# A change to a kernel

A Trainium2 kernel in Tile for eight cores. Each change is traced through the code before it is run; then its result is given, and at the end why.

## The inputs

From the reference program:

~~~python
kernel_name = 'mk_seq_preln_d1_jaxref_r8_a8c573'
_drawn_inputs = setup_float32
def setup_float32(seed: int=0):
    np.random.seed(seed)
    _w = jnp.asarray
    def _L0_attn_setup():
        import jax, jax.numpy as jnp
        import numpy as np
        B, T, E, H = (2, 256, 128, 16)
        D = E // H
        key = jax.random.key(0)
        k = jax.random.split(key, 6)
        return {'x': jax.random.normal(k[0], (B, T, E), dtype=jnp.float32), 'w_att_val': jax.random.normal(k[1], (H, D, D), dtype=jnp.float32) * (6.0 / D) ** 0.5, 'wv_w': jax.random.normal(k[2], (E, E), dtype=jnp.float32) * E ** (-0.5), 'wv_b': jnp.zeros((E,), dtype=jnp.float32), 'out_w': jax.random.normal(k[3], (E, E), dtype=jnp.float32) * E ** (-0.5), 'out_b': jnp.zeros((E,), dtype=jnp.float32)}
    _L0_attn_in = _L0_attn_setup()
    def _L0_ffn_setup():
        import jax, jax.numpy as jnp
        import numpy as np
        B, T, C, E, K, CAP, H = (8, 256, 128, 8, 2, 512, 512)
        key = jax.random.key(0)
        ks = jax.random.split(key, 6)
        s = 0.02
        return {'x': jax.random.normal(ks[0], (B, T, C), jnp.float32), 'rw1': s * jax.random.normal(ks[1], (C, H), jnp.float32), 'rb1': jnp.zeros((H,), jnp.float32), 'rw2': s * jax.random.normal(ks[2], (H, E), jnp.float32), 'rb2': jnp.zeros((E,), jnp.float32), 'ew1': s * jax.random.normal(ks[3], (E, C, H), jnp.float32), 'eb1': jnp.zeros((E, H), jnp.float32), 'ew2': s * jax.random.normal(ks[4], (E, H, C), jnp.float32), 'eb2': jnp.zeros((E, C), jnp.float32)}
    _L0_ffn_in = _L0_ffn_setup()
    _d = {'L0_attn_x': _L0_attn_in['x'], 'L0_attn_w_att_val': _L0_attn_in['w_att_val'], 'L0_attn_wv_w': _L0_attn_in['wv_w'], 'L0_attn_wv_b': _L0_attn_in['wv_b'], 'L0_attn_out_w': _L0_attn_in['out_w'], 'L0_attn_out_b': _L0_attn_in['out_b'], 'L0_ffn_rw1': _L0_ffn_in['rw1'], 'L0_ffn_rb1': _L0_ffn_in['rb1'], 'L0_ffn_rw2': _L0_ffn_in['rw2'], 'L0_ffn_rb2': _L0_ffn_in['rb2'], 'L0_ffn_ew1': _L0_ffn_in['ew1'], 'L0_ffn_eb1': _L0_ffn_in['eb1'], 'L0_ffn_ew2': _L0_ffn_in['ew2'], 'L0_ffn_eb2': _L0_ffn_in['eb2']}
    _x0 = _d['L0_attn_x']
    _d['L0_attn_x'] = jax.random.normal(jax.random.fold_in(jax.random.key(0), 1), (8, 512, 128), dtype=_x0.dtype)
    del _x0
    return _d
def setup_float32(seed=0):
    import zlib
    import numpy as np
    out = dict(_drawn_inputs(seed))
    spreads = {'L0_attn_wv_b': (0.0, 0.1),
     'L0_attn_out_b': (0.0, 0.1),
     'L0_ffn_rb1': (0.0, 0.1),
     'L0_ffn_rb2': (0.0, 0.1),
     'L0_ffn_eb1': (0.0, 0.757),
     'L0_ffn_eb2': (0.0, 0.1)}
    factors = {'L0_ffn_ew1': 2.693}
    for name, (base, spread) in spreads.items():
        noise = np.random.default_rng([zlib.crc32(name.encode()), seed]).standard_normal(out[name].shape)
        drawn = base * np.exp(spread * noise) if base else spread * noise
        out[name] = jnp.asarray(drawn.astype(out[name].dtype))
    for name, factor in factors.items():
        out[name] = (out[name] * factor).astype(out[name].dtype)
    return out
def setup_inputs():
    return {k: jnp.asarray(v).astype(jnp.bfloat16) for k, v in setup_float32(0).items()}
~~~

## The kernel

This version passes the check below.

~~~python
import numpy as np
import ml_dtypes
import concourse.bass as bass
import concourse.tile as tile
from concourse import mybir
from concourse.replica_groups import get_dma_mask_from_physical
from concourse.libnrt import CoreAddress, logical_to_physical_core_id
BF = mybir.dt.bfloat16
F32 = mybir.dt.float32
AF = mybir.ActivationFunctionType
OP = mybir.AluOpType
PSUM = bass.MemoryType.PSUM
def input_shard_spec():
    return {"L0_attn_x": (("core_a", "core_b", "hbm"), None, None)}
def kernel(tc, ins, outs):
    nc = tc.nc
    out = outs[0]
    x_d = ins["L0_attn_x"]
    NCH, NH, D, E, NE, HID = 4, 16, 8, 128, 8, 512
    cmat = np.zeros((128, 256), np.float32)
    cmat[:, 0:128] = np.eye(128)
    cmat[:, 128:256] = np.triu(np.ones((128, 128)), 1)
    cmat_d = nc.inline_tensor(cmat.astype(ml_dtypes.bfloat16), name="cmat")
    rk = np.zeros((8, 8, 128), np.float32)
    for p in range(8):
        rk[p, :p, :] = 1.0
    rk_d = nc.inline_tensor(rk, name="rankmask")
    SCALE = 1.0 / float(np.sqrt(8.0))
    groups = [list(range(8))]
    with (
        tc.tile_pool(name="const", bufs=1) as cp,
        tc.tile_pool(name="pp", bufs=8) as pp,
        tc.tile_pool(name="hp", bufs=4) as hp,
        tc.tile_pool(name="wk", bufs=2) as wk,
        tc.tile_pool(name="sc", bufs=5, space=PSUM) as scp,
        tc.tile_pool(name="zp", bufs=1, space=PSUM) as zp,
        tc.tile_pool(name="mp", bufs=1, space=PSUM) as mp,
        tc.tile_pool(name="op", bufs=1, space=PSUM) as op_,
    ):
        xt = cp.tile([128, NCH, E], BF, name="xt")
        cm = cp.tile([128, 256], BF, name="cm")
        wbd = cp.tile([128, 4, 128], BF, name="wbd")
        wvn = cp.tile([128, 128], BF, name="wvn")
        won = cp.tile([128, 128], BF, name="won")
        wvb = cp.tile([128, 1], BF, name="wvb")
        outb = cp.tile([1, 128], BF, name="outb")
        rb2b = cp.tile([128, NE], BF, name="rb2b")
        wraw = cp.tile([128, 9, HID], BF, name="wraw")
        wlast = cp.tile([128, 9, HID], BF, name="wlast")
        w1 = cp.tile([128, 9, HID], BF, name="w1")
        w2 = cp.tile([128, NE, 4, E], BF, name="w2")
        rw2 = cp.tile([128, 4, NE], BF, name="rw2")
        b2b = cp.tile([128, NE, E], BF, name="b2b")
        rmask = cp.tile([8, 128], F32, name="rmask")
        ident, tri = cm[:, 0:128], cm[:, 128:256]
        rw1_d, ew1_d = ins["L0_ffn_rw1"], ins["L0_ffn_ew1"]
        xpad = cp.tile([128, NCH, NH, 32], BF, name="xpad")
        nc.gpsimd.memset(wbd[:].bitcast(mybir.dt.uint32), 0)
        nc.gpsimd.memset(xpad[:].bitcast(mybir.dt.uint32), 0)
        nc.gpsimd.memset(xpad[:, :, :, 8:9], 1.0)
        nc.sync.dma_start(out=xt[:], in_=x_d.rearrange("b (p c) e -> p (b c) e", c=NCH))
        nc.scalar.dma_start(out=cm[:], in_=cmat_d[:])
        nc.scalar.dma_start(out=wvn[:], in_=ins["L0_attn_wv_w"][:, :])
        watt = ins["L0_attn_w_att_val"].rearrange("(g j) d e -> j d g e", j=4)
        for j in range(4):
            nc.sync.dma_start(out=wbd[32 * j:32 * j + 8, :, 32 * j:32 * j + 8], in_=watt[j])
        nc.sync.dma_start(out=won[:], in_=ins["L0_attn_out_w"][:, :])
        nc.sync.dma_start(out=wvb[:], in_=ins["L0_attn_wv_b"].rearrange("(p o) -> p o", o=1))
        nc.sync.dma_start(out=outb[:], in_=ins["L0_attn_out_b"].rearrange("(o e) -> o e", o=1))
        nc.sync.dma_start(out=wraw[:, 0, :], in_=rw1_d[:, :])
        nc.sync.dma_start(out=wlast[:, 0, :], in_=rw1_d[127:128, :].broadcast_to([128, HID]))
        nc.sync.dma_start(out=wraw[:, 1:9, :], in_=ew1_d.rearrange("e c h -> c e h"))
        nc.sync.dma_start(
            out=wlast[:, 1:9, :],
            in_=ew1_d[:, 127:128, :].rearrange("e c h -> c e h").broadcast_to([128, NE, HID]),
        )
        nc.sync.dma_start(out=rw2[:], in_=ins["L0_ffn_rw2"].rearrange("(j p) e -> p j e", p=128))
        nc.sync.dma_start(
            out=rb2b[:], in_=ins["L0_ffn_rb2"].rearrange("(o e) -> o e", o=1).broadcast_to([128, NE]))
        nc.sync.dma_start(out=w2[:], in_=ins["L0_ffn_ew2"].rearrange("e (j p) c -> p e j c", p=128))
        nc.sync.dma_start(
            out=b2b[:],
            in_=ins["L0_ffn_eb2"].rearrange("(o e) c -> o e c", o=1).broadcast_to([128, NE, E]),
        )
        pid = nc.sync.partition_id()
        nc.sync.dma_start(out=rmask[:], in_=rk_d[bass.ds(pid, 1)].rearrange("o r m -> (o r) m"))
        cnt_sb = cp.tile([1, 8], F32, name="cnt_sb")
        cnt_all = cp.tile([8, 8], F32, name="cnt_all")
        mine = [cp.tile([128, E], BF, name=f"mine{c}") for c in range(NCH)]
        fin = [cp.tile([128, 8, E], BF, name=f"fin{c}") for c in range(NCH)]
        dgs = [cp.tile([128, NE, 128], BF, name=f"dg{c}") for c in range(NCH)]
        ones_row = cp.tile([1, 128], BF, name="ones_row")
        ones_col = cp.tile([128, 1], BF, name="ones_col")
        eps = cp.tile([128, 1], F32, name="eps")
        vaug = cp.tile([128, NCH, NH, 9], BF, name="vaug")
        x2 = [cp.tile([128, 128], BF, name=f"x2_{i}") for i in range(2)]
        nc.vector.memset(eps[:], 1e-5)
        nc.vector.memset(ones_row[:], 1.0)
        nc.vector.memset(ones_col[:], 1.0)
        nc.gpsimd.memset(vaug[:, :, :, 8:9], 1.0)
        for i in range(2):
            nc.gpsimd.memset(x2[i][:, 127:128], 1.0)
        nc.scalar.preload_act_table_set("natural_log_exp_and_others")
        with tc.collective(replica_groups=groups, sems=5, shared_outs=[cnt_all[:]] + [f[:] for f in fin]) as cc, tc.manual_schedule():
            s_cnt, *s_fin = cc.sems
            st = wk.tile([128, NCH, 6], F32, name="st")
            mv = wk.tile([128, NCH, 2], F32, name="mv")
            for c in range(NCH):
                nc.vector.bn_stats(out=st[:, c, :], in_=xt[:, c, :])
            for c in range(NCH):
                nc.vector.bn_aggr(out=mv[:, c, :], in_=st[:, c, :])
            lnv = wk.tile([128, NCH], F32, name="lnv")
            rstd = wk.tile([128, NCH], F32, name="rstd")
            nc.scalar.activation(lnv[:], mv[:, :, 1], AF.Ln, bias=eps[:])
            nc.scalar.activation(rstd[:], lnv[:], AF.Exp, scale=-0.5)
            xn = cp.tile([128, NCH, E], BF, name="xn")
            for c in range(NCH):
                nc.vector.tensor_scalar(
                    out=xpad[:, c, :, 0:8], in0=xt[:, c, :].rearrange("p (h d) -> p h d", d=8),
                    scalar1=mv[:, c, 0:1], scalar2=rstd[:, c:c + 1], op0=OP.subtract, op1=OP.mult,
                )
            def norm_x(c):
                nc.vector.tensor_scalar(
                    out=xn[:, c, :], in0=xt[:, c, :], scalar1=mv[:, c, 0:1], scalar2=rstd[:, c:c + 1],
                    op0=OP.subtract, op1=OP.mult,
                )
            xg = cp.tile([128, 4, 512], BF, name="xg")
            xw = cp.tile([128, 4, 512], BF, name="xw")
            wvT = cp.tile([128, 128], BF, name="wvT")
            woT = cp.tile([128, 128], BF, name="woT")
            xT = cp.tile([128, 512], BF, name="xT")
            xres = cp.tile([128, NCH, E], F32, name="xres")
            cb = cp.tile([128, 128], F32, name="cb")
            x1 = cp.tile([128, NCH, E], F32, name="x1")
            x2T = cp.tile([128, NCH, 128], BF, name="x2T")
            yall = cp.tile([128, NCH, NE, E], BF, name="yall")
            mask = cp.tile([128, NCH, NE], BF, name="mask")
            gate = cp.tile([128, NCH, NE], F32, name="gate")
            ob = op_.tile([128, 512], F32, name="o")
            o_r = ob[:, 0:144].rearrange("p (h d) -> p h d", d=9)
            hop_a = ob[:, 144:208].bitcast(BF)
            hop_b = ob[:, 256:384]
            hop_c = ob[:, 384:392]
            def group_t(g, t):
                for c in range(NCH):
                    nc.tensor.transpose(t[:, 128 * c:128 * c + 128], xpad[:, c, 4 * g:4 * g + 4, :], ident)
                nc.vector.tensor_copy(out=xg[:, g, :], in_=t)
            def xw_chunk(c, g0, g1, pool, name, act):
                t = pool.tile([128, 4, 128], F32, name=name)
                for g in range(g0, g1):
                    nc.tensor.matmul(
                        t[:, g, :], lhsT=wbd[:, g, :], rhs=xg[:, g, 128 * c:128 * c + 128], start=True, stop=True)
                gs, cs = slice(g0, g1), slice(128 * c, 128 * c + 128)
                if act:
                    nc.scalar.activation(xw[:, gs, cs], t[:, gs, :], AF.Copy)
                else:
                    nc.vector.tensor_copy(out=xw[:, gs, cs], in_=t[:, gs, :])
            pss, pts = {}, {}
            def burst(p):
                c, g = divmod(p, 4)
                for j in range(4):
                    pss[4 * p + j] = scp.tile([128, 4, 128], F32, name="s")
                for js in ((0, 0), (1, 0), (2, 0), (0, 1), (1, 1), (2, 1), (0, 2), (1, 2), (2, 2), (3, 0),
                           (0, 3), (1, 3), (2, 3), (3, 1), (3, 2), (3, 3)):
                    j, s = js
                    nc.tensor.matmul(
                        pss[4 * p + j][:, s, :],
                        lhsT=xg[32 * j:32 * j + 32, g, 128 * s:128 * s + 128],
                        rhs=xw[32 * j:32 * j + 32, g, 128 * c:128 * c + 128],
                        start=True, stop=True,
                    )
            def expo(m):
                pt = pts[m] = pp.tile([128, 4, 128], BF, name="p")
                nc.scalar.activation(pt[:], pss.pop(m)[:], AF.Exp, scale=SCALE)
            def pv(m):
                h = m % 16
                pt = pts.pop(m)
                for s in range(4):
                    nc.tensor.matmul(
                        o_r[:, h, :], lhsT=pt[:, s, :], rhs=vaug[:, s, h, :], start=(s == 0), stop=(s == 3))
            def post(c):
                rz = wk.tile([128, NH, 1], F32, name="rz")
                nc.vector.reciprocal(out=rz[:], in_=o_r[:, :, 8:9])
                on = wk.tile([128, NH, 8], BF, name="on")
                nc.vector.tensor_tensor(out=on[:], in0=o_r[:, :, 0:8], in1=rz[:].broadcast_to([128, NH, 8]), op=OP.mult)
                yield
                nc.tensor.transpose(hop_a, on[:].rearrange("p h d -> p (h d)"), ident)
                oT = wk.tile([128, 128], BF, name="oT")
                nc.vector.tensor_copy(out=oT[:], in_=hop_a)
                yield
                nc.tensor.matmul(hop_b, lhsT=oT[:], rhs=woT[:], start=True, stop=True)
                nc.vector.tensor_tensor(out=x1[:, c, :], in0=hop_b, in1=xres[:, c, :], op=OP.add)
                st2 = wk.tile([128, 6], F32, name="st2")
                mv2 = wk.tile([128, 2], F32, name="mv2")
                nc.vector.bn_stats(out=st2[:], in_=x1[:, c, :])
                nc.vector.bn_aggr(out=mv2[:], in_=st2[:])
                yield
                l2 = wk.tile([128, 1], F32, name="l2")
                r2 = wk.tile([128, 1], F32, name="r2")
                nc.scalar.activation(l2[:], mv2[:, 1:2], AF.Ln, bias=eps[:])
                nc.scalar.activation(r2[:], l2[:], AF.Exp, scale=-0.5)
                xx = x2[c % 2]
                nc.vector.tensor_scalar(
                    out=xx[:, 0:127], in0=x1[:, c, 0:127], scalar1=mv2[:, 0:1], scalar2=r2[:],
                    op0=OP.subtract, op1=OP.mult,
                )
                yield
                nc.tensor.transpose(hop_a, xx[:], ident)
                nc.vector.tensor_copy(out=x2T[:, c, :], in_=hop_a)
                yield
                z = scp.tile([128, 4, 128], F32, name="s") if c == 3 else zp.tile([128, 4, 128], F32, name="z")
                for j in range(4):
                    nc.tensor.matmul(z[:, j, :], lhsT=w1[:, 0, 128 * j:128 * j + 128], rhs=x2T[:, c, :], start=True, stop=True)
                hr = wk.tile([128, 4, 128], BF, name="hr")
                nc.vector.tensor_scalar(out=hr[:], in0=z[:], scalar1=0.0, scalar2=None, op0=OP.max)
                yield
                for j in range(4):
                    nc.tensor.matmul(hop_c, lhsT=hr[:, j, :], rhs=rw2[:, j, :], start=(j == 0), stop=(j == 3))
                ls = wk.tile([128, 8], F32, name="ls")
                nc.vector.tensor_tensor(out=ls[:], in0=hop_c, in1=rb2b[:], op=OP.add)
                mx = wk.tile([128, 8], F32, name="mx")
                nc.vector.max(out=mx[:], in_=ls[:])
                nc.vector.tensor_scalar(out=mask[:, c, :], in0=ls[:], scalar1=mx[:, 1:2], scalar2=None, op0=OP.is_ge)
                df = wk.tile([128, 8], F32, name="df")
                nc.gpsimd.tensor_scalar(out=df[:], in0=ls[:], scalar1=mx[:, 0:1], scalar2=None, op0=OP.subtract)
                yield
                ex = wk.tile([128, 8], F32, name="ex")
                nc.scalar.activation(ex[:], df[:], AF.Exp)
                eg = wk.tile([128, 8], F32, name="eg")
                sm = wk.tile([128, 1], F32, name="sm")
                nc.vector.scalar_tensor_tensor(
                    out=eg[:], in0=ls[:], scalar=mx[:, 1:2], in1=ex[:], op0=OP.is_ge, op1=OP.mult, accum_out=sm[:],
                )
                rs = wk.tile([128, 1], F32, name="rs")
                nc.vector.reciprocal(out=rs[:], in_=sm[:])
                nc.gpsimd.tensor_scalar(out=gate[:, c, :], in0=eg[:], scalar1=rs[:], scalar2=None, op0=OP.mult)
            hhs, ys = {}, {}
            def l1(i, pool, name, act):
                c, e = divmod(i, 8)
                z = pool.tile([128, 4, 128], F32, name=name)
                for j in range(4):
                    nc.tensor.matmul(z[:, j, :], lhsT=w1[:, 1 + e, 128 * j:128 * j + 128], rhs=x2T[:, c, :], start=True, stop=True)
                hh = hhs[i] = hp.tile([128, 4, 128], BF, name="h")
                if act:
                    nc.scalar.activation(hh[:], z[:], AF.Relu)
                else:
                    nc.vector.tensor_scalar(out=hh[:], in0=z[:], scalar1=0.0, scalar2=None, op0=OP.max)
            def l2(i, pool, name):
                c, e = divmod(i, 8)
                if e % 4 == 0:
                    ys[c] = pool.tile([128, 4, E], F32, name=name)
                hh = hhs.pop(i)
                for j in range(4):
                    nc.tensor.matmul(ys[c][:, e % 4, :], lhsT=hh[:, j, :], rhs=w2[:, e, j, :], start=(j == 0), stop=(j == 3))
                if e % 4 == 3:
                    nc.vector.tensor_tensor(out=yall[:, c, e - 3:e + 1, :], in0=ys[c][:], in1=b2b[:, e - 3:e + 1, :], op=OP.add)
            norm_x(0)
            norm_x(1)
            group_t(0, scp.tile([128, 512], BF, name="s")[:])
            norm_x(2)
            norm_x(3)
            xw_chunk(0, 0, 1, scp, "s", True)
            group_t(1, mp.tile([128, 512], BF, name="m")[:])
            burst(0)
            expo(0)
            t = zp.tile([128, 256], BF, name="z")
            nc.tensor.transpose(t[:, 0:128], wvn[:], ident)
            nc.tensor.transpose(t[:, 128:256], won[:], ident)
            xw_chunk(0, 1, 2, mp, "m", False)
            nc.vector.tensor_copy(out=wvT[:], in_=t[:, 0:128])
            nc.vector.tensor_copy(out=woT[:], in_=t[:, 128:256])
            t = zp.tile([128, 512], BF, name="z")
            for c in range(NCH):
                nc.tensor.transpose(t[:, 128 * c:128 * c + 128], xn[:, c, :], ident)
            nc.vector.tensor_copy(out=xT[:], in_=t[:])
            group_t(2, mp.tile([128, 512], BF, name="m")[:])
            expo(1)
            burst(1)
            t = zp.tile([128, NCH, NH, 8], F32, name="z")
            for c in range(NCH):
                nc.tensor.matmul(t[:, c, :, :], lhsT=xT[:, 128 * c:128 * c + 128], rhs=wvT[:], start=True, stop=True)
            nc.vector.tensor_copy(out=vaug[:, :, :, 0:8], in_=t[:])
            group_t(3, ob[:, 0:256].bitcast(BF))
            xw_chunk(0, 2, 4, mp, "m", False)
            expo(2)
            expo(3)
            nc.gpsimd.tensor_tensor(out=w1[:, 0, :], in0=wraw[:, 0, :], in1=wlast[:, 0, :], op=OP.subtract)
            nc.sync.dma_start(out=w1[127:128, 0, :], in_=ins["L0_ffn_rb1"].rearrange("(o h) -> o h", o=1))
            for i in range(1, 9):
                nc.gpsimd.tensor_tensor(out=w1[:, i, :], in0=wraw[:, i, :], in1=wlast[:, i, :], op=OP.subtract)
            for c in range(NCH):
                nc.gpsimd.memset(fin[c][:].bitcast(mybir.dt.uint32), 0)
            nc.sync.dma_start(out=w1[127:128, 1:9, :], in_=ins["L0_ffn_eb1"].rearrange("(o e) h -> o e h", o=1))
            def setup_res():
                t = mp.tile([128, 128], F32, name="m")
                nc.tensor.matmul(t[:], lhsT=wvb[:].broadcast_to([128, 128]), rhs=woT[:], start=True, stop=False)
                nc.tensor.matmul(t[:], lhsT=ones_row[:], rhs=outb[:], start=False, stop=True)
                nc.vector.tensor_copy(out=cb[:], in_=t[:])
                for c in range(NCH):
                    nc.gpsimd.tensor_tensor(out=xres[:, c, :], in0=xt[:, c, :], in1=cb[:], op=OP.add)
            HOPS = (2, 3, 6, 8, 9, 12, 14)
            gens = {}
            n1 = n2 = 0
            def hops(m):
                for c in list(gens):
                    if m - 16 * (c + 1) in HOPS:
                        next(gens[c], None)
            for m in range(3, 64):
                j, p = m % 4, m // 4
                if j in (2, 3) and m - 16 * (m // 16) in (6, 14):
                    hops(m)
                if m + 1 < 64:
                    expo(m + 1)
                if j == 1 and p + 1 < 16:
                    burst(p + 1)
                if j == 0:
                    for i in range(0 if m == 4 else m - 2, m):
                        pv(i)
                if j == 2:
                    pv(m - 2)
                    pv(m - 1)
                if m >= 16 and m % 16 == 0:
                    gens[m // 16 - 1] = post(m // 16 - 1)
                    next(gens[m // 16 - 1])
                if m % 16 not in (6, 14):
                    hops(m)
                if m == 7:
                    setup_res()
                if m in (8, 11, 14):
                    xw_chunk((m - 8) // 3 + 1, 0, 4, zp, "z", False)
                if (p % 2 == 0 and j == 1) or (p % 2 == 1 and j in (0, 3)):
                    if n2 < n1:
                        l2(n2, mp, "m")
                        n2 += 1
                    if m >= 28 and m % 16 != 9 and 16 * (n1 // 8 + 1) + 12 <= m:
                        l1(n1, zp, "z", False)
                        n1 += 1
            pv(62)
            pv(63)
            gens[3] = post(3)
            next(gens[3])
            gen = gens[3]
            ybank = [0]
            def unit(act):
                nonlocal n1, n2
                if n1 < 32:
                    l1(n1, scp, "s", act)
                    n1 += 1
                while n2 < n1 - 2 or (n1 == 32 and n2 < 32):
                    if n2 % 4 == 0:
                        ybank[0] ^= 1
                    l2(n2, *((mp, "m") if ybank[0] else (zp, "z")))
                    n2 += 1
                    if n2 >= n1 - 1 and n1 < 32:
                        break
            for hop in range(7):
                next(gen, None)
                for _ in range(2 if hop in (0, 1, 2) else 1):
                    if n1 < 24:
                        unit(hop != 4)
            while n1 < 24:
                unit(True)
            for _ in gen:
                pass
            cps = ob[0:1, 400:408]
            for c in range(NCH):
                nc.tensor.matmul(cps, lhsT=ones_col[:], rhs=mask[:, c, :], start=(c == 0), stop=(c == 3))
            nc.vector.tensor_copy(out=cnt_sb[:], in_=cps)
            inc = cc.remote_dma_broadcast_einops(cnt_all[:], cnt_sb[:], remote_sem=s_cnt, repeat="R p c -> S (R p) c")
            cc.wait_inc(s_cnt, inc, acquire=[cnt_all[:]])
            while n1 < 32:
                unit(n1 % 2 == 0)
            po = ob[:, 0:32].rearrange("p (c e) -> p c e", e=8)
            for cq in range(NCH):
                nc.tensor.matmul(
                    po, lhsT=tri, rhs=mask[:, cq:cq + 1, :].broadcast_to([128, NCH, NE]), start=(cq == 0), stop=False,
                )
            for cq in range(NCH):
                for c in range(cq + 1, NCH):
                    nc.tensor.matmul(po[:, c, :], lhsT=ident, rhs=mask[:, cq, :], start=False, stop=False)
            for c in range(NCH):
                nc.tensor.matmul(po[:, c, :], lhsT=rmask[:], rhs=cnt_all[:], start=False, stop=(c == 3))
            gk = wk.tile([128, NCH, NE], F32, name="gk")
            nc.vector.scalar_tensor_tensor(out=gk[:], in0=po, scalar=512.0, in1=gate[:], op0=OP.is_lt, op1=OP.mult)
            for c in range(NCH):
                dg = dgs[c]
                for e in range(NE):
                    if e < 5:
                        nc.vector.tensor_scalar(out=dg[:, e, :], in0=ident, scalar1=gk[:, c, e:e + 1], scalar2=None, op0=OP.mult)
                    else:
                        nc.scalar.activation(dg[:, e, :], ident, AF.Copy, scale=gk[:, c, e:e + 1])
                ps = scp.tile([128, E], F32, name="s")
                for e in range(NE):
                    nc.tensor.matmul(ps[:], lhsT=dg[:, e, :], rhs=yall[:, c, e, :], start=(e == 0), stop=(e == NE - 1))
                nc.vector.tensor_tensor(out=mine[c][:], in0=ps[:], in1=x1[:, c, :], op=OP.add)
            for arm in tc.SwitchCoreId([mybir.EngineType.Pool], n=128):
                r = arm.logical % 8
                if r == 0:
                    total = 0
                    for q in range(1, 8):
                        sender = logical_to_physical_core_id(arm.logical + q, 0)
                        total += bin(get_dma_mask_from_physical(sender, arm.pa.phys)).count("1")
                    for c in range(NCH):
                        cc.wait_inc(s_fin[c], total, acquire=[fin[c][:]])
                else:
                    tp = logical_to_physical_core_id(arm.logical - r, 0)
                    tgt = CoreAddress.from_physical(tp)
                    for c in range(NCH):
                        cc.remote_dma(
                            fin[c][:, r, :], mine[c][:], remote_sem=s_fin[c],
                            pid=tgt.pnc, routing_id=tgt.rid,
                            dma_engine_mask=get_dma_mask_from_physical(arm.pa.phys, tp),
                        )
            ov = out.rearrange("b (p c) e -> p b c e", c=NCH)
            for c in range(NCH):
                nc.scalar.dma_start(out=ov[:, 0, c, :], in_=mine[c][:])
            for c in range(NCH):
                nc.sync.dma_start(out=ov[:, 1:8, c, :], in_=fin[c][:, 1:8, :])
~~~

## The check

Each version is built for the chip and then run in the instruction-level simulator with its race detector on. The run must end, and the outputs must be finite and agree with the reference within bounds. A version can fail by a data race, a semaphore race, a deadlock, NaN or inf, wrong values, a read of memory that it has not written, or a refusal by the build. The simulator fills memory that was never written with NaN and refuses most reads of bytes that still belong to an earlier tile. Tile gives a tile its slot at its first write; tiles of one tag take their slots in the order in which the code first writes them, while other ready work may be reordered; a deadlock over slots is found when the kernel is built. The race detector takes semaphore waits and drains, with what follows from them, as order. Queue order serves between TensorE's matmuls and transposes, except in the row-tile case below; on another engine it does not order a compute instruction's write after an earlier compute instruction's read, whatever the distance. It also counts as data races, when nothing orders them, two engines on one PSUM bank and 32-partition quadrant, reads included; two matmuls from different row tiles of one tiling mode into one bank and quadrant; and two Pool instructions in which different Q7 cores both read or both write the same 16 partitions, the cores being counted from each operand's start partition. A wait on an engine's compute instruction covers its earlier compute instructions. Most reads of SBUF or PSUM bytes last written under another tensor's name are refused, padding included.

## Change 1, to the kernel above

~~~diff
--- before.py
+++ after.py
@@ -94,6 +94,8 @@
         eps = cp.tile([128, 1], F32, name="eps")
         vaug = cp.tile([128, NCH, NH, 9], BF, name="vaug")
         x2 = [cp.tile([128, 128], BF, name=f"x2_{i}") for i in range(2)]
+        wz = cp.tile([128, 512], BF, name="wz")
+        nc.vector.memset(wz[:], 0.0)
         nc.vector.memset(eps[:], 1e-5)
         nc.vector.memset(ones_row[:], 1.0)
         nc.vector.memset(ones_col[:], 1.0)
@@ -141,6 +143,10 @@
             hop_a = ob[:, 144:208].bitcast(BF)
             hop_b = ob[:, 256:384]
             hop_c = ob[:, 384:392]
+            def warm(n):
+                t = zp.tile([128, 512], F32, name="z")
+                for _ in range(n):
+                    nc.tensor.matmul(t[:], lhsT=wz[:, 0:128], rhs=wz[:], start=True, stop=True)
             def group_t(g, t):
                 for c in range(NCH):
                     nc.tensor.transpose(t[:, 128 * c:128 * c + 128], xpad[:, c, 4 * g:4 * g + 4, :], ident)
@@ -208,11 +214,22 @@
                 nc.tensor.transpose(hop_a, xx[:], ident)
                 nc.vector.tensor_copy(out=x2T[:, c, :], in_=hop_a)
                 yield
-                z = scp.tile([128, 4, 128], F32, name="s") if c == 3 else zp.tile([128, 4, 128], F32, name="z")
-                for j in range(4):
-                    nc.tensor.matmul(z[:, j, :], lhsT=w1[:, 0, 128 * j:128 * j + 128], rhs=x2T[:, c, :], start=True, stop=True)
                 hr = wk.tile([128, 4, 128], BF, name="hr")
-                nc.vector.tensor_scalar(out=hr[:], in0=z[:], scalar1=0.0, scalar2=None, op0=OP.max)
+                if c < 3:
+                    z = zp.tile([128, 4, 128], F32, name="z")
+                    for j in range(4):
+                        nc.tensor.matmul(z[:, j, :], lhsT=w1[:, 0, 128 * j:128 * j + 128], rhs=x2T[:, c, :], start=True, stop=True)
+                    nc.vector.tensor_scalar(out=hr[:], in0=z[:], scalar1=0.0, scalar2=None, op0=OP.max)
+                else:
+                    for q in range(2):
+                        z = scp.tile([128, 2, 128], F32, name="s")
+                        for j in range(2):
+                            jj = 2 * q + j
+                            nc.tensor.matmul(z[:, j, :], lhsT=w1[:, 0, 128 * jj:128 * jj + 128], rhs=x2T[:, c, :], start=True, stop=True)
+                        if q == 0:
+                            nc.vector.tensor_scalar(out=hr[:, 0:2, :], in0=z[:], scalar1=0.0, scalar2=None, op0=OP.max)
+                        else:
+                            nc.scalar.activation(hr[:, 2:4, :], z[:], AF.Relu)
                 yield
                 for j in range(4):
                     nc.tensor.matmul(hop_c, lhsT=hr[:, j, :], rhs=rw2[:, j, :], start=(j == 0), stop=(j == 3))
@@ -235,16 +252,19 @@
                 nc.vector.reciprocal(out=rs[:], in_=sm[:])
                 nc.gpsimd.tensor_scalar(out=gate[:, c, :], in0=eg[:], scalar1=rs[:], scalar2=None, op0=OP.mult)
             hhs, ys = {}, {}
-            def l1(i, pool, name, act):
+            zs = {}
+            yq = []
+            def l1(i, pool, name):
                 c, e = divmod(i, 8)
-                z = pool.tile([128, 4, 128], F32, name=name)
+                z = zs[i] = pool.tile([128, 4, 128], F32, name=name)
                 for j in range(4):
                     nc.tensor.matmul(z[:, j, :], lhsT=w1[:, 1 + e, 128 * j:128 * j + 128], rhs=x2T[:, c, :], start=True, stop=True)
+            def relu(i, act):
                 hh = hhs[i] = hp.tile([128, 4, 128], BF, name="h")
                 if act:
-                    nc.scalar.activation(hh[:], z[:], AF.Relu)
+                    nc.scalar.activation(hh[:], zs.pop(i)[:], AF.Relu)
                 else:
-                    nc.vector.tensor_scalar(out=hh[:], in0=z[:], scalar1=0.0, scalar2=None, op0=OP.max)
+                    nc.vector.tensor_scalar(out=hh[:], in0=zs.pop(i)[:], scalar1=0.0, scalar2=None, op0=OP.max)
             def l2(i, pool, name):
                 c, e = divmod(i, 8)
                 if e % 4 == 0:
@@ -253,123 +273,141 @@
                 for j in range(4):
                     nc.tensor.matmul(ys[c][:, e % 4, :], lhsT=hh[:, j, :], rhs=w2[:, e, j, :], start=(j == 0), stop=(j == 3))
                 if e % 4 == 3:
-                    nc.vector.tensor_tensor(out=yall[:, c, e - 3:e + 1, :], in0=ys[c][:], in1=b2b[:, e - 3:e + 1, :], op=OP.add)
+                    yq.append((c, e, ys[c]))
+            def yevac():
+                while yq:
+                    c, e, y = yq.pop(0)
+                    nc.vector.tensor_tensor(out=yall[:, c, e - 3:e + 1, :], in0=y[:], in1=b2b[:, e - 3:e + 1, :], op=OP.add)
+            warm(8)
+            twv = ob[:, 0:128].bitcast(BF)
+            nc.tensor.transpose(twv[:, 0:128], wvn[:], ident)
+            nc.tensor.transpose(twv[:, 128:256], won[:], ident)
+            nc.vector.tensor_copy(out=wvT[:], in_=twv[:, 0:128])
+            nc.vector.tensor_copy(out=woT[:], in_=twv[:, 128:256])
+            group_t(0, scp.tile([128, 512], BF, name="s")[:])
             norm_x(0)
-            norm_x(1)
-            group_t(0, scp.tile([128, 512], BF, name="s")[:])
-            norm_x(2)
-            norm_x(3)
             xw_chunk(0, 0, 1, scp, "s", True)
             group_t(1, mp.tile([128, 512], BF, name="m")[:])
             burst(0)
             expo(0)
-            t = zp.tile([128, 256], BF, name="z")
-            nc.tensor.transpose(t[:, 0:128], wvn[:], ident)
-            nc.tensor.transpose(t[:, 128:256], won[:], ident)
             xw_chunk(0, 1, 2, mp, "m", False)
-            nc.vector.tensor_copy(out=wvT[:], in_=t[:, 0:128])
-            nc.vector.tensor_copy(out=woT[:], in_=t[:, 128:256])
+            expo(1)
+            group_t(2, mp.tile([128, 512], BF, name="m")[:])
+            group_t(3, ob[:, 128:384].bitcast(BF))
+            norm_x(1)
+            norm_x(2)
+            norm_x(3)
+            burst(1)
+            xw_chunk(0, 2, 4, mp, "m", False)
             t = zp.tile([128, 512], BF, name="z")
             for c in range(NCH):
                 nc.tensor.transpose(t[:, 128 * c:128 * c + 128], xn[:, c, :], ident)
             nc.vector.tensor_copy(out=xT[:], in_=t[:])
-            group_t(2, mp.tile([128, 512], BF, name="m")[:])
-            expo(1)
-            burst(1)
-            t = zp.tile([128, NCH, NH, 8], F32, name="z")
+            expo(2)
+            t = mp.tile([128, NCH, NH, 8], F32, name="m")
             for c in range(NCH):
                 nc.tensor.matmul(t[:, c, :, :], lhsT=xT[:, 128 * c:128 * c + 128], rhs=wvT[:], start=True, stop=True)
             nc.vector.tensor_copy(out=vaug[:, :, :, 0:8], in_=t[:])
-            group_t(3, ob[:, 0:256].bitcast(BF))
-            xw_chunk(0, 2, 4, mp, "m", False)
-            expo(2)
             expo(3)
-            nc.gpsimd.tensor_tensor(out=w1[:, 0, :], in0=wraw[:, 0, :], in1=wlast[:, 0, :], op=OP.subtract)
+            def fold(i0, i1):
+                for i in range(i0, i1):
+                    nc.gpsimd.tensor_tensor(out=w1[:, i, :], in0=wraw[:, i, :], in1=wlast[:, i, :], op=OP.subtract)
+            fold(0, 1)
             nc.sync.dma_start(out=w1[127:128, 0, :], in_=ins["L0_ffn_rb1"].rearrange("(o h) -> o h", o=1))
-            for i in range(1, 9):
-                nc.gpsimd.tensor_tensor(out=w1[:, i, :], in0=wraw[:, i, :], in1=wlast[:, i, :], op=OP.subtract)
-            for c in range(NCH):
-                nc.gpsimd.memset(fin[c][:].bitcast(mybir.dt.uint32), 0)
-            nc.sync.dma_start(out=w1[127:128, 1:9, :], in_=ins["L0_ffn_eb1"].rearrange("(o e) h -> o e h", o=1))
             def setup_res():
                 t = mp.tile([128, 128], F32, name="m")
                 nc.tensor.matmul(t[:], lhsT=wvb[:].broadcast_to([128, 128]), rhs=woT[:], start=True, stop=False)
                 nc.tensor.matmul(t[:], lhsT=ones_row[:], rhs=outb[:], start=False, stop=True)
                 nc.vector.tensor_copy(out=cb[:], in_=t[:])
+                nc.gpsimd.tensor_tensor(out=xres[:, 0, :], in0=xt[:, 0, :], in1=cb[:], op=OP.add)
+                fold(1, 4)
+                nc.gpsimd.tensor_tensor(out=xres[:, 1, :], in0=xt[:, 1, :], in1=cb[:], op=OP.add)
+                fold(4, 9)
+                nc.sync.dma_start(out=w1[127:128, 1:9, :], in_=ins["L0_ffn_eb1"].rearrange("(o e) h -> o e h", o=1))
+                for c in (2, 3):
+                    nc.gpsimd.tensor_tensor(out=xres[:, c, :], in0=xt[:, c, :], in1=cb[:], op=OP.add)
                 for c in range(NCH):
-                    nc.gpsimd.tensor_tensor(out=xres[:, c, :], in0=xt[:, c, :], in1=cb[:], op=OP.add)
-            HOPS = (2, 3, 6, 8, 9, 12, 14)
+                    nc.gpsimd.memset(fin[c][:].bitcast(mybir.dt.uint32), 0)
+            HOPS = (2, 4, 7, 10, 12, 15, 18)
             gens = {}
             n1 = n2 = 0
-            def hops(m):
+            due = {}
+            def hops(m, only):
                 for c in list(gens):
-                    if m - 16 * (c + 1) in HOPS:
+                    d = m - 16 * (c + 1)
+                    if d in HOPS and (d in (7, 18)) == only:
                         next(gens[c], None)
             for m in range(3, 64):
                 j, p = m % 4, m // 4
-                if j in (2, 3) and m - 16 * (m // 16) in (6, 14):
-                    hops(m)
+                hops(m, True)
                 if m + 1 < 64:
                     expo(m + 1)
                 if j == 1 and p + 1 < 16:
                     burst(p + 1)
-                if j == 0:
-                    for i in range(0 if m == 4 else m - 2, m):
+                if m in (6, 8):
+                    for i in range(0 if m == 6 else 4, 4 if m == 6 else 8):
                         pv(i)
-                if j == 2:
+                elif m > 8 and j in (0, 2):
                     pv(m - 2)
                     pv(m - 1)
                 if m >= 16 and m % 16 == 0:
                     gens[m // 16 - 1] = post(m // 16 - 1)
                     next(gens[m // 16 - 1])
-                if m % 16 not in (6, 14):
-                    hops(m)
+                hops(m, False)
+                for i in due.pop(m, ()):
+                    relu(i, False)
+                yevac()
                 if m == 7:
                     setup_res()
                 if m in (8, 11, 14):
                     xw_chunk((m - 8) // 3 + 1, 0, 4, zp, "z", False)
+                if m < 28 and j in (0, 2) or m in (7, 9):
+                    warm(1)
                 if (p % 2 == 0 and j == 1) or (p % 2 == 1 and j in (0, 3)):
-                    if n2 < n1:
+                    if n2 < n1 and n2 in hhs:
                         l2(n2, mp, "m")
                         n2 += 1
-                    if m >= 28 and m % 16 != 9 and 16 * (n1 // 8 + 1) + 12 <= m:
-                        l1(n1, zp, "z", False)
+                    if m % 16 != 12 and 16 * (n1 // 8 + 1) + 15 <= m:
+                        l1(n1, zp, "z")
+                        due.setdefault(min(63, m + (2 if j == 1 else 1)), []).append(n1)
                         n1 += 1
+            for i in due.pop(63, ()):
+                relu(i, False)
+            gen = post(3)
             pv(62)
             pv(63)
-            gens[3] = post(3)
-            next(gens[3])
-            gen = gens[3]
-            ybank = [0]
-            def unit(act):
-                nonlocal n1, n2
-                if n1 < 32:
-                    l1(n1, scp, "s", act)
-                    n1 += 1
-                while n2 < n1 - 2 or (n1 == 32 and n2 < 32):
-                    if n2 % 4 == 0:
-                        ybank[0] ^= 1
-                    l2(n2, *((mp, "m") if ybank[0] else (zp, "z")))
-                    n2 += 1
-                    if n2 >= n1 - 1 and n1 < 32:
-                        break
-            for hop in range(7):
-                next(gen, None)
-                for _ in range(2 if hop in (0, 1, 2) else 1):
+            next(gen)
+            ybank = 0
+            def start_unit(act):
+                nonlocal n1
+                l1(n1, scp, "s")
+                relu(n1, act)
+                n1 += 1
+            def end_unit():
+                nonlocal n2, ybank
+                if n2 % 4 == 0:
+                    ybank ^= 1
+                l2(n2, *((zp, "z") if ybank else (mp, "m")))
+                n2 += 1
+            start_unit(True)
+            while n2 < n1 - 1:
+                end_unit()
+            for n, flush in ((1, False), (3, True), (1, False), (1, False), (1, True), (0, False)):
+                next(gen)
+                for i in range(n):
                     if n1 < 24:
-                        unit(hop != 4)
-            while n1 < 24:
-                unit(True)
+                        start_unit(True)
+                        if i == 0 and flush:
+                            yevac()
+                        end_unit()
+            cps = ob[0:1, 400:408]
+            for c in range(NCH):
+                nc.tensor.matmul(cps, lhsT=ones_col[:], rhs=mask[:, c, :], start=(c == 0), stop=(c == 3))
+            nc.vector.tensor_copy(out=cnt_sb[:], in_=cps)
             for _ in gen:
                 pass
-            cps = ob[0:1, 400:408]
-            for c in range(NCH):
-                nc.tensor.matmul(cps, lhsT=ones_col[:], rhs=mask[:, c, :], start=(c == 0), stop=(c == 3))
-            nc.vector.tensor_copy(out=cnt_sb[:], in_=cps)
             inc = cc.remote_dma_broadcast_einops(cnt_all[:], cnt_sb[:], remote_sem=s_cnt, repeat="R p c -> S (R p) c")
             cc.wait_inc(s_cnt, inc, acquire=[cnt_all[:]])
-            while n1 < 32:
-                unit(n1 % 2 == 0)
             po = ob[:, 0:32].rearrange("p (c e) -> p c e", e=8)
             for cq in range(NCH):
                 nc.tensor.matmul(
@@ -378,21 +416,30 @@
             for cq in range(NCH):
                 for c in range(cq + 1, NCH):
                     nc.tensor.matmul(po[:, c, :], lhsT=ident, rhs=mask[:, cq, :], start=False, stop=False)
-            for c in range(NCH):
-                nc.tensor.matmul(po[:, c, :], lhsT=rmask[:], rhs=cnt_all[:], start=False, stop=(c == 3))
+            while n2 < 32:
+                if n1 < 32:
+                    start_unit(n1 % 2 == 0)
+                if n1 - n2 > 2 or n1 == 32:
+                    end_unit()
+                    yevac()
+            nc.tensor.matmul(
+                po, lhsT=rmask[:], rhs=cnt_all[:].unsqueeze(1).broadcast_to([8, NCH, NE]), start=False, stop=True)
             gk = wk.tile([128, NCH, NE], F32, name="gk")
             nc.vector.scalar_tensor_tensor(out=gk[:], in0=po, scalar=512.0, in1=gate[:], op0=OP.is_lt, op1=OP.mult)
-            for c in range(NCH):
-                dg = dgs[c]
-                for e in range(NE):
-                    if e < 5:
-                        nc.vector.tensor_scalar(out=dg[:, e, :], in0=ident, scalar1=gk[:, c, e:e + 1], scalar2=None, op0=OP.mult)
-                    else:
-                        nc.scalar.activation(dg[:, e, :], ident, AF.Copy, scale=gk[:, c, e:e + 1])
-                ps = scp.tile([128, E], F32, name="s")
-                for e in range(NE):
-                    nc.tensor.matmul(ps[:], lhsT=dg[:, e, :], rhs=yall[:, c, e, :], start=(e == 0), stop=(e == NE - 1))
-                nc.vector.tensor_tensor(out=mine[c][:], in0=ps[:], in1=x1[:, c, :], op=OP.add)
+            pfs = {}
+            for c in range(NCH + 1):
+                if c < NCH:
+                    dg = dgs[c]
+                    for e in range(NE):
+                        if e % 8 in (2, 5, 7):
+                            nc.scalar.activation(dg[:, e, :], ident, AF.Copy, scale=gk[:, c, e:e + 1])
+                        else:
+                            nc.vector.tensor_scalar(out=dg[:, e, :], in0=ident, scalar1=gk[:, c, e:e + 1], scalar2=None, op0=OP.mult)
+                    ps = pfs[c] = scp.tile([128, E], F32, name="s")
+                    for e in range(NE):
+                        nc.tensor.matmul(ps[:], lhsT=dg[:, e, :], rhs=yall[:, c, e, :], start=(e == 0), stop=(e == NE - 1))
+                if c:
+                    nc.vector.tensor_tensor(out=mine[c - 1][:], in0=pfs[c - 1][:], in1=x1[:, c - 1, :], op=OP.add)
             for arm in tc.SwitchCoreId([mybir.EngineType.Pool], n=128):
                 r = arm.logical % 8
                 if r == 0:
~~~

### Trace

1. The diff, in order.
 - `wz` is a new const tile of 1 KiB per partition, memset on VectorE; `warm(n)` writes a `z` tile (zp, one bank) and nothing reads it.
 - `post`: for c == 3 the router layer splits into two `s` tiles. `l1` loses its evacuation to `relu`, through `zs`. `l2` defers its add through `yq`/`yevac`.
 - Prologue: the wvT/woT transposes move into `ob` 0:128 and `group_t(3)` into `ob` 128:384; the V tile takes tag `m`; `norm_x` moves; the fold is split, and the `fin` memsets go into `setup_res`.
 - Loop: `HOPS = (2, 4, 7, 10, 12, 15, 18)`, two `hops` passes, `due`, later `pv`, and warm-up matmuls.
 - Tail: `start_unit`/`end_unit`, an earlier count, a single matmul with `rmask`, another split of `dg`, and a delayed `mine`.

2. `wz` and `warm`: is `wz` written before it is read? `nc.vector.memset(wz[:], 0.0)` covers all 512 columns under that name. The lhsT is 128 columns and the output is 512 fp32, which is one bank. All eight matmuls use `start=True`, and TensorE keeps them in order. In the loop, warm runs for even m < 28 or at 7 and 9, while `l1` first runs at m = 31, so no `l1` tile is pending. This closes.

3. Prologue in `ob`: fp32 columns 0:128 viewed as BF hold 256 elements, enough for two transposes; columns 128:384 hold 512. Both regions are copied out by VectorE before `pv(0)` in code, and they are the same tile, so Tile tracks the overlap with `o_r` (0:144). `woT` is written before `setup_res` and `wvT` before V. `xn` has all four `norm_x` calls ahead of the xT transposes. This closes.

4. Slots of `s` (five): after burst(0), expo(0) and expo(1) come before burst(1). Three of its tiles find slots (one free, two released). The fourth, first written at (3, 0), needs expo(2). ScalarE's next operation after expo(1) is expo(2), which reads a tile of burst(0) and nothing later, so no cycle forms.

5. Slots of `p` (eight): does the later `pv` overflow them? At m = 6, expo(7) makes tiles 0 to 7, exactly eight, and pv(0..3) follows. At m = 7, expo(8) takes tile 0's slot, which pv(0) has left. At m = 8, pv(4..7) runs; from m = 10 there are two per even step. This closes.

6. Slot of `z` (one) with the deferred relu: can another `z` tile be written before a pending relu in code order? Slots for `l1` are m%16 = 1, 4, 7, 9, 15 (12 is excluded). The relu falls at 3, 5, 8, 11 and 16 respectively. The router's `z` comes at d = 12, after 11 and before 15. At m = 63, `due` is filled again under key 63 after that key was popped, and `for i in due.pop(63, ())` catches it. This closes.

7. Slot of `m` and `yq`, by hand: `l1` runs at m = 31, 33, 36, 39, 41, 47, 49, 52, 55, 57, 63, so n1 = 11. `l2` runs at 33, 36, 39, 41, 44, 49, 52, 55, 57, 60, so n2 = 10. The bank ending at m = 41 is evacuated by `yevac` at 42, before `l2(4)` at 44; that of 55 at 56, before 57.
 In the tail, l2(10) and l2(11) finish the `m` tile. The flush in the unit group of 3 evacuates it, and l2(12) opens `z`, whose relu(10) is already issued. l2(16) opens `m`, already evacuated. In the later loop `while n2 < 32`, `yevac` follows every `end_unit`. This closes.

8. `post(3)`: seven yields. The first `next` reaches yield 1 and the six in the tail reach yield 7, after `mask[:, 3, :]`. The counts may therefore be formed there, and `for _ in gen` writes `gate[:, 3, :]`. `cps` at 400:408 does not overlap `hop_c` at 384:392. This closes.

9. The other generators: does each run to its end? Creation at m = 16(c+1) reaches yield 1. The six hops d = 2, 4, 7, 10, 12, 15 reach yield 7. The last, d = 18, runs `ex`, `eg`, `rs` and `gate[:, c, :]`.
 - c = 0: d = 18 is m = 34, which runs.
 - c = 1: d = 18 is m = 50, which runs.
 - c = 2: d = 18 is m = 66. The loop is `for m in range(3, 64)`, so it stops at 63, which is d = 15.
 After the loop `gen = post(3)` and `for _ in gen: pass` touch only chunk 3, and no line advances `gens[2]` again. The removed version had 14 as its largest hop, so m = 62 finished chunk 2. Here `gate[:, 2, :]` is never written, though `mask[:, 2, :]` is, at m = 63.

10. Who reads it? `nc.vector.scalar_tensor_tensor(out=gk[:], in0=po, scalar=512.0, in1=gate[:], ...)` reads all four chunks. `gate` is a tile of the const pool made only once, so no earlier tile of its tag left values in its bytes; the simulator holds NaN there. 1 or 0 times NaN is NaN in `gk[:, 2, :]`. `dg` then becomes NaN in every element, since zeros of `ident` times NaN are NaN. The sum for chunk 2 is NaN, and so are `mine[2]` and the output rows.

11. Remaining places. The matmul with `rmask` has [8, 128] by [8, 4, 8] fp32 operands into 32 columns, on an open group whose bits were set by the first matmul; matmuls in between go to other banks, so it accumulates. The `dg` copies with scale on ScalarE take an fp32 [128, 1] operand. The `mine` delay keeps at most two `ps` tiles of five. The `fin` memsets still precede the send on Pool in code order.

12. Forecast. Nothing found stops the build or makes a cycle of slots. The missing last hop of chunk 2 is certain on every schedule. It first shows as NaN in `gk`, read from `gate`, and then in the output. A refusal as an unwritten read is the nearest alternative, but the stated simulator fills such bytes with NaN and refuses only another tile's bytes.

Verdict before the run: it produces NaN or inf (chance of passing: 4 in 100).

### Result

The version read memory that it had not written, or went out of bounds.

~~~text
concourse.bass_interp.WorkerFailure: Worker process crashed during simulation: 1 (exit code 1), 2 (exit code 1), 3 (exit code 1), 4 (exit code 1), 5 (exit code 1), 7 (exit code 1), 8 (exit code 1)
Worker 1 raised RuntimeError: Attempt to read data for sbuf tensor gate_222 (id: 59) accessed memory that's partially uninitialized
(The other workers' errors are in this exception's `raised`, and on stderr.)
~~~

## Trying a fix

Step 9 found this: `gate_222` is the tile `gate`, partially uninitialized because `gate[:, 2, :]` awaits hop 18, due at m = 66. The repair resumes `gens[2]` once after the loop; chunks 0 and 1 already finish. Step 10's reader meets a refusal.

~~~diff
--- before.py
+++ after.py
@@ -374,4 +374,5 @@
             for i in due.pop(63, ()):
                 relu(i, False)
+            next(gens[2], None)
             gen = post(3)
             pv(62)
~~~

`gens[2]` stands at its seventh yield after m = 63, so one resume writes `gate[:, 2, :]` before `gk` reads it. The resumed part uses no PSUM, and its `wk` tiles precede those of chunk 3 under two buffers, so no cycle of slots appears. The remaining risk is a fault hidden behind the refusal, in the reordered tail or the moved `fin` memsets. Chance of passing: 88 in 100.

The patched version passed the check.

The run confirms that one resume of `gens[2]` ends the refusal, and that no further fault the check sees lay behind it, the moved `fin` memsets included; the patched version was not run on a chip. It cures the fault: the left-out write is now made. No part of the change is given up; chunk 2's last stage is merely placed ahead of `post(3)`. Any place after the loop and before `gk` in code would supply the write too.

## Why change 1 failed

The rule comes from the check: a version can fail by a read of memory that it has not written. Before the change these lines were protected by a largest hop of 14, which ended chunk 2 at m = 62, inside the loop; nothing after the loop had to drain it. By the code a chip would be harmed too: chunk 2's expert outputs would be scaled by whatever those bytes hold (not run).

The trace in hindsight. The cause was right, but the forecast kind was not: NaN was forecast, and the run refused the read. Step 9 decided it: "d = 18 is m = 66", past the last trip at 63.

Step 12 is false in "refuses only another tile's bytes": the check also lists a read of memory not written. Step 10's "1 or 0 times NaN is NaN in `gk[:, 2, :]`" never came about, nor did the NaN that step 10 derives from it in `dg`, in `mine[2]` and in the output rows, nor step 12's "It first shows as NaN in `gk`", because the read itself was refused (of the workers that crashed, only worker 1's error is printed).

The other counts recheck: n1 = 11, n2 = 10, seven yields, eight `p` tiles. The failing run did not settle step 11's ordering of the `fin` memsets, but the patched version keeps those memsets and passed.

To carry over. When a change to a software-pipelined loop moves a generator's last hop later, add each generator's start to its largest hop, compare it with the loop's last trip, and check that the epilogue drains every generator left unfinished. Where nothing has written those bytes, most reads of its unwritten result are refused by this check as uninitialized.
